# A change to a kernel

A Trainium2 kernel in raw Bass. Each change is traced through the code before it is run; then its result is given, and at the end why.

## The kernel

This version passes the check below. Parts that the changes do not touch are left out, as marked.

~~~python
from contextlib import ExitStack
import numpy as np
import concourse.bass as bass
from concourse import mybir
F32 = mybir.dt.float32
F32R = mybir.dt.float32r
ALU = mybir.AluOpType
ACT = mybir.ActivationFunctionType
AX = mybir.AxisListType
P = 128
N = 1024
D = 128
NT = N // P
HALF = 512
CHUNK = 512
E = 64
class Schedule:
    def __init__(self, keys):
        self.keys = keys
        self.tiles = -(-keys // P)
        self.chunks = -(-keys // CHUNK)
# ... lines 22 to 67 stand in the diff
        self.half_maxima = len(self.maxima[0])
        self.lead = []
    def units(self, chunks):
        out = []
        for c in chunks:
            keys = self.chunk_keys(c)
            if keys == CHUNK:
                out += [(t, 1, c, c, 0, CHUNK) for t in range(4)]
                continue
            at = 0
            if keys >= CHUNK // 2:
                out += [(t, 2, c, c, 0, CHUNK // 2) for t in (0, 2)]
                at = CHUNK // 2
# ... lines 81 to 91 left out
        return job[0] in ("Q", "K", "V") or job == ("M", 0)
    def job(self, p, job, end=False):
        return len(self.lead) + p * len(self.jobs) + (self.jobs_at_end if end else self.jobs).index(job)
# ... lines 95 to 98 left out
    def chunk_keys(self, c):
        return min(CHUNK, self.keys - c * CHUNK)
    def tile_keys(self, t):
        return min(P, self.keys - t * P)
    def step(self, p, half, t):
        return p * self.steps + half * self.tiles + t
    def reduced(self, p, half, kind, k=0):
# ... lines 106 to 108 left out
        at = {"two": k + (k // self.five if fives else 0), "five": (k + 1) * (self.five + 1) - 1,
# ... lines 110 to 115 left out
        self.p, self.par, self.hp = p, par, hp
        self.first = isinstance(p, int) and p == 0
# ... lines 118 to 129 left out
def attention(nc, held, name, pairs, keys, X, ident, w, bias, xt, src=None, C=P, src_in=None, scale=0.125):
    plan = Schedule(keys)
    TILES, CHUNKS, STEPS, ALT = plan.tiles, plan.chunks, plan.steps, plan.alt
    BUFS, GROUPS = plan.bufs, plan.groups
    ALT_KEYS = TILES * P - ALT * CHUNK
    ALT_END = keys - ALT * CHUNK
    with ExitStack() as ctx:
        def sb(n, shape, dt=F32):
            return ctx.enter_context(nc.sbuf_tensor(f"{name}_{n}", shape, dt))
        def sem(n):
            return held.enter_context(nc.semaphore(f"{name}_{n}"))
        if ALT:
            KHM, KLM = sb("KHM", [P, ALT * CHUNK], F32R), sb("KLM", [P, ALT * CHUNK], F32R)
        KHA = [sb(f"KHA{i}", [P, ALT_KEYS], F32R) for i in range(2)]
        KLA = [sb(f"KLA{i}", [P, ALT_KEYS], F32R) for i in range(2)]
        QH = [sb(f"QH{i}", [P, HALF], F32R) for i in range(4)]
# ... lines 146 to 152 stand in the diff
            WHOLE, FIVE, ODD = plan.pairs_of_tiles, plan.five, TILES % 2
            TWOS = sb("TWOS", [P, FIVE, 2, HALF - SPLIT])
            FIVES = sb("FIVES", [P, WHOLE // FIVE + ODD, 2, HALF - SPLIT])
        SH = [sb(f"SH{i}", [P, HALF], F32R) for i in range(2)]
        ONE = sb("ONE", [P, P], F32R)
        NM = sb("NM", [P, 4, 2, 64])
        MX = sb("MX", [P, 4, 2, plan.columns])
        OT = sb("OT", [P, HALF])
        RDEN = sb("RDEN", [P, HALF])
        WO = sb("WO", [P, D])
        ones = sb("ones", [P, P])
        BIAS = sb("BIAS", [P, D])
        def psum(n, banks):
            return ctx.enter_context(nc.psum_tensor(f"{name}_{n}", [P, 512 * banks], F32))
        S = [psum(f"S{i}", 2) for i in range(2)]
        XB = psum("XB", 2)
        O = psum("O", 1)
        SIDE = psum("SIDE", 1)
        filled, bias_in, bias_added = sem("filled"), sem("bias_in"), sem("bias_added")
        wq_in, wk_in, wv_in, wo_in = [sem(n) for n in ("wq_in", "wk_in", "wv_in", "wo_in")]
        side_done, side_act, side_free = sem("side_done"), sem("side_act"), sem("side_free")
        x_done, x_free, shift_ready = sem("x_done"), sem("x_free"), sem("shift_ready")
# ... lines 175 to 180 stand in the diff
        def high_parts(pair, job, end):
            if pair is None:
                return QK_LEAD.index(job) + 1
# ... lines 184 to 189 stand in the diff
            if plan.of_next(job):
                return pair.next()
            return pair.back() if job[0] in "DY" and job[1] == 1 else pair
        def absent(pair, job):
            return pair is not None and pair.first and job[0] in "DY" and job[1] == 1
        def side_jobs(half, group, place, end):
            job = plan.side[half].get((group, place))
            return [] if job is None or (end and plan.of_next(job)) else [job]
        def maxima_at(half, group, place, end):
            if end and half == 1:
                return []
# ... lines 201 to 207 stand in the diff
            if c + 1 < CHUNKS:
# ... lines 209 to 215 stand in the diff
        QK_JOBS = [j for j in plan.jobs if j[0] in "QK"]
        QK_END = [j for j in plan.jobs_at_end if j[0] in "QK"]
        def k_at(par, c):
# ... lines 219 to 224 stand in the diff
            return (XB, *S)[i % 3]
        with nc.Block() as block:
            @block.sync
            def _(sp):
                sp.dma_start(BIAS[:], bias.partition_broadcast(P)).then_inc(bias_in, 16)
                def load_q(p):
                    sp.dma_start(WQ[:], w[0][p, :, :]).then_inc(wq_in, 16)
                def load_k(p):
                    sp.dma_start(WK[0:C, :], w[1][p, :, :]).then_inc(wk_in, 16)
                def load_v(p):
                    sp.dma_start(WV[0:C, :], w[2][p, :, :]).then_inc(wv_in, 16)
                def load_o(p):
                    sp.dma_start(WO[:], w[3][p, :, :]).then_inc(wo_in, 16)
                load_q(0)
                load_k(0)
                load_v(0)
                load_o(0)
                def period(pair, two_more):
                    if pair.first:
                        sp.wait_ge(side_done, plan.lead.index(("Q", 1)) + 1)
                        load_q(1)
                        sp.wait_ge(side_done, plan.lead.index(("K", CHUNKS - 1)) + 1)
# ... lines 247 to 269 stand in the diff
                        period(Pair(1 + 2 * it, 1, it), True)
                        period(Pair(2 + 2 * it, 0, it + 1), True)
                period(pair_at(pairs - 3), True)
                period(pair_at(pairs - 2), False)
                sp.wait_ge(side_done, plan.job(pairs - 1, ("Y", 1), True) + 1)
                load_o(pairs - 1)
            @block.gpsimd
            def _(pool):
# ... lines 278 to 296 left out
                def add(pair, half, t):
                    if t == 0:
                        return
                    kp = plan.tile_keys(t)
                    tile = PR[:, (half * TILES + t) % BUFS, :, 0:SPLIT]
                    out = SUM[half][:, :, 0:SPLIT]
                    pool.wait_ge(p_done, plan.step(pair.p, half, t) + 1)
                    if t == 1:
                        if not pair.first:
                            if half == 0:
                                pool.wait_ge(side_done, plan.job(pair.p - 1, ("D", 0)) + 1)
                            else:
                                pool.wait_ge(side_done, plan.job(pair.p, ("D", 1)) + 1)
# ... lines 310 to 313 left out
                    pool.tensor_tensor(out[0:kp], out[0:kp], tile[0:kp], ALU.add).then_inc(summed, 1)
# ... lines 315 to 320 left out
            def _(act):
                def side(pair, job, end):
                    if job[0] not in ("Q", "K", "V"):
                        return
                    n = number(pair, job, end)
                    to = of_pair(pair, job)
                    act.wait_ge(side_done, n + 1)
                    if job[0] == "Q":
                        qh, _ = q_at(to.par, job[1])
# ... lines 330 to 352 stand in the diff
                    if half == 0:
                        act.wait_ge(side_done, plan.job(pair.p, ("Y", 1), end) + 1)
                    else:
                        act.wait_ge(side_done, plan.job(pair.p, ("Y", 0), end) + 1)
                    act.activation(OT[:], O[:], ACT.Copy).then_inc(evac, 1)
                def probabilities(pair, half, t):
                    u = half * TILES + t
                    g = plan.step(pair.p, half, t)
                    kp = plan.tile_keys(t)
                    act.wait_ge(s_done, g + 1)
                    if not (pair.first and u < BUFS):
                        act.wait_ge(pv_done, g - BUFS + 1)
# ... lines 365 to 367 left out
                        b_half, b_t = divmod(was, TILES)
                        if plan.wide and b_t < 2 * WHOLE:
                            act.wait_ge(reduced, plan.reduced(owner.p, b_half, "two", b_t // 2))
                        elif plan.wide:
                            act.wait_ge(reduced, plan.reduced(owner.p, b_half, "odd"))
                    act.activation(PR[0:kp, u % BUFS, :, :].rearrange("p h q -> p (h q)"), S[u % 2][0:kp, :], ACT.Exp)\
                       .then_inc(p_done, 1)
                for kind, job in LEAD:
                    if kind == "side":
                        side(None, job, False)
# ... lines 378 to 388 stand in the diff
                                if half:
                                    take_output(pair, 0, end)
                                elif not pair.first:
                                    take_output(pair.back(), 1, False)
                over_pairs(act, pairs, period)
                take_output(LAST, 1, True)
            @block.vector
            def _(dve):
                dve.wait_ge(bias_in, 16)
                dve.tensor_tensor(X[:], X[:], BIAS[:].unsqueeze(1).broadcast_to([P, NT, D]), ALU.add)\
                   .then_inc(bias_added, 1)
                def output(half, n):
                    dve.wait_ge(side_free, n)
                    xt = X[:, 4 * half:4 * half + 4, :].rearrange("p t d -> p (t d)")
                    dve.tensor_tensor(xt, SIDE[:], xt, ALU.add).then_inc(side_free, 1)
                def divide(pair, half, parts, end=False):
                    n = plan.job(pair.p, ("D", half), end)
                    for i in parts:
                        if i == 0:
                            dve.wait_ge(side_done, n + 1)
                        q = slice(i * P, (i + 1) * P)
                        if absent(pair, ("D", half)):
                            if i == 3:
                                dve.wait_ge(side_free, n)
                                dve.engine_nop().then_inc(side_free, 1)
                            continue
                        each = dve.reciprocal(RDEN[:, q], SIDE[:, q])
                        if i == 3:
                            each.then_inc(side_free, 1)
                def normalise(pair, half, end=False):
                    if absent(pair, ("D", half)):
                        return
                    to = of_pair(pair, ("D", half))
                    dve.wait_ge(side_free, plan.job(pair.p, ("D", half), end) + 1)
                    dve.wait_ge(evac, 2 * to.p + half + 1)
                    dve.tensor_tensor(OT[:], OT[:], RDEN[:], ALU.mult).then_inc(normal, 1)
                def side(pair, job, end):
                    kind = job[0]
                    n = number(pair, job, end)
                    to = of_pair(pair, job)
                    if kind in "VD":
                        return
                    if absent(pair, job):
                        dve.wait_ge(side_done, n + 1)
                        dve.wait_ge(side_free, n)
                        dve.engine_nop().then_inc(side_free, 1)
                        return
                    dve.wait_ge(side_done, n + 1)
                    if kind == "Q":
                        qh, ql = q_at(to.par, job[1])
                        dve.wait_ge(side_act, high_parts(pair, job, end))
# ... lines 440 to 449 stand in the diff
                    else:
# ... lines 451 to 456 stand in the diff
                    dve.tensor_reduce(MX[:, q:q + tiles, :, column], bank[:].rearrange("p (h k) -> p h k", h=2)
                                      [:, :, 0:tiles * m].rearrange("p h (q k) -> p q h k", q=tiles), AX.X, ALU.max)\
                       .then_inc(x_free, 1)
                def total(out, terms):
                    dve.tensor_reduce(out, terms.rearrange("p s h q -> p h q s"), AX.X, ALU.add).then_inc(reduced, 1)
                def sum_of_two(pair, half, group):
                    a, b = sorted((half * TILES + t) % BUFS for t in (2 * group, 2 * group + 1))
                    dve.wait_ge(p_done, plan.step(pair.p, half, 2 * group + 1) + 1)
                    if group % FIVE == 0 and not (pair.first and half == 0 and group == 0):
                        dve.wait_ge(reduced, plan.reduced(pair.p, half, "two", group) - 1)
                    total(TWOS[:, group % FIVE, :, :], PR[:, a:b + 1:b - a, :, SPLIT:HALF])
                    if group % FIVE == FIVE - 1:
                        dve.wait_ge(reduced, plan.reduced(pair.p, half, "five", group // FIVE) - 1)
                        total(FIVES[:, group // FIVE, :, :], TWOS[:])
                def sum_of_all(pair, half):
                    if ODD:
                        kp = plan.tile_keys(TILES - 1)
                        dve.wait_ge(p_done, plan.step(pair.p, half, TILES - 1) + 1)
                        dve.wait_ge(reduced, plan.reduced(pair.p, half, "odd") - 1)
                        dve.tensor_copy(FIVES[0:kp, WHOLE // FIVE, :, :],
                                        PR[0:kp, (half * TILES + TILES - 1) % BUFS, :, SPLIT:HALF]).then_inc(reduced, 1)
                    if not pair.first:
                        if half == 0:
                            dve.wait_ge(side_done, plan.job(pair.p - 1, ("D", 0)) + 1)
                        else:
                            dve.wait_ge(side_done, plan.job(pair.p, ("D", 1)) + 1)
                    dve.wait_ge(reduced, plan.reduced(pair.p, half, "all") - 1)
                    total(SUM[half][:, :, SPLIT:HALF], FIVES[:])
                def shift(count):
                    dve.wait_ge(x_free, count)
                    dve.tensor_reduce(NM[:, :, :, 0], MX[:], AX.X, ALU.max, negate=True).then_inc(shift_ready, 1)
                dve.wait_ge(filled, FILLS)
# ... lines 489 to 494 stand in the diff
                        side(None, job, False)
                def period(pair, end):
                    for half in range(2):
                        for group in range(GROUPS):
                            def maxima(place):
                                for i in maxima_at(half, group, place, end):
                                    maximum(plan.maximum(pair.p, half, i), XB, plan.maxima[half][i])
                            after = group - plan.division[half]
                            maxima(0)
                            if plan.wide and group:
                                sum_of_two(pair, half, group - 1)
                            if after == 1:
                                divide(pair, 1 - half, (2, 3), end)
                            if group == GROUPS - 1 and not (end and half):
                                shift(plan.maximum(pair.p, half, plan.half_maxima))
                            maxima(1)
                            if after == 0:
# ... lines 512 to 517 stand in the diff
                            for job in side_jobs(half, group, 1, end):
                                side(pair, job, end)
                        if plan.wide:
                            sum_of_all(pair, half)
                over_pairs(dve, pairs, period)
                n = plan.final_job(pairs, 0)
                dve.wait_ge(side_done, n + 1)
                dve.reciprocal(RDEN[:], SIDE[:]).then_inc(side_free, 1)
                dve.wait_ge(side_free, n + 1)
                dve.wait_ge(evac, 2 * pairs)
                dve.tensor_tensor(OT[:], OT[:], RDEN[:], ALU.mult).then_inc(normal, 1)
                dve.wait_ge(side_done, n + 2)
                output(1, n + 1)
            @block.tensor
            def _(pe):
# ... lines 533 to 550 left out
                def values(c, to, bank):
                    m = plan.chunk_keys(c)
                    last = None
                    pe.wait_ge(wv_in, 16 * (to.p + 1))
# ... lines 555 to 559 left out
                def side(pair, job, end):
                    kind = job[0]
                    n = number(pair, job, end)
                    to = of_pair(pair, job)
                    last = None
                    if pair is not None or n:
                        pe.wait_ge(side_free, n)
                    if absent(pair, job):
                        last = pe.matmul(SIDE[0:1, 0:1], ident[:, 0:1], ident[:, 0:1], start=True, stop=True)
                    elif kind == "Q":
                        pe.wait_ge(wq_in, 16 * (to.p + 1))
                        last = in_columns(SIDE[:], WQ[:], xt[:, job[1] * HALF:(job[1] + 1) * HALF])
                    elif kind == "K":
                        c, m = job[1], plan.chunk_keys(job[1])
                        pe.wait_ge(wk_in, 16 * (to.p + 1))
# ... lines 575 to 577 left out
                    elif kind == "M":
                        pe.wait_ge(shift_ready, 1 if pair is None else 2 * to.p + job[1] + 1)
# ... lines 580 to 582 left out
                    elif kind == "D":
                        pe.wait_ge(summed, plan.added(to.p, job[1], TILES - 1))
                        if plan.wide:
                            pe.wait_ge(reduced, plan.reduced(to.p, job[1], "all"))
                        last = denominators(job[1])
                    else:
                        pe.wait_ge(normal, 2 * to.p + job[1] + 1)
                        pe.wait_ge(wo_in, 16 * (to.p + 1))
                        last = outputs()
                    last.then_inc(side_done, 1)
                def maximum(pair, half, bank, unit):
                    q, tiles, c, _, first, m = unit
                    last = None
                    for t in range(tiles):
# ... lines 597 to 605 stand in the diff
                    pe.wait_ge(x_free, plan.maximum(pair.p, half, i))
                    if half == 1:
                        pe.wait_ge(side_free, plan.job(pair.p, ("K", unit[2])) + 1)
                    maximum(pair.next() if half else pair, 1 - half, XB, unit)
                def scores(pair, half, t, end):
# ... lines 611 to 616 stand in the diff
                            pe.wait_ge(side_free, len(plan.lead))
                        else:
                            pe.wait_ge(side_free, plan.job(pair.p - 1, ("M", 0)) + 1)
                    if not (pair.first and u < 2):
                        pe.wait_ge(p_done, g - 1)
                    qh, ql = q_at(pair.par, half)
# ... lines 623 to 634 stand in the diff
                    kp = plan.tile_keys(t)
                    if t == 0:
                        if half or not pair.first:
                            pe.wait_ge(evac, 2 * pair.p + half)
                        if half == 0 and pair.first:
                            pe.wait_ge(v_taken, CHUNKS)
# ... lines 641 to 647 stand in the diff
                if src_in is not None:
                    pe.wait_ge(*src_in)
                for kind, job in LEAD:
                    if kind == "side":
                        side(None, job, False)
                    elif kind == "V":
# ... lines 654 to 660 stand in the diff
                        pe.wait_ge(side_free, plan.lead.index(("K", unit[2])) + 1)
                        maximum(pair_at(0), 0, lead_bank(job), unit)
                def period(pair, end):
                    for half in range(2):
                        for group in range(GROUPS):
                            def maxima(place):
                                for i in maxima_at(half, group, place, end):
                                    next_maximum(pair, half, end, i)
                            def sides(place):
                                for job in side_jobs(half, group, place, end):
# ... lines 671 to 691 left out
                pe.wait_ge(side_free, n)
                pe.wait_ge(summed, plan.added(pairs - 1, 1, TILES - 1))
# ... lines 694 to 696 left out
                denominators(1).then_inc(side_done, 1)
                pe.wait_ge(wo_in, 16 * pairs)
                pe.wait_ge(normal, 2 * pairs)
                pe.wait_ge(side_free, n + 1)
                outputs().then_inc(side_done, 1)
# ... lines 702 to 707 left out
def layer_norm(nc, sems, name, eps, src, XH, XT, ident, load=None):
    with ExitStack() as ctx:
        def sb(n, shape, dt=F32):
            return ctx.enter_context(nc.sbuf_tensor(f"{name}_{n}", shape, dt))
# ... lines 712 to 719 left out
        with nc.Block() as block:
            if load is not None:
                @block.sync
                def _(sp):
                    for dst, dram in load:
                        sp.dma_start(dst, dram).then_inc(sems.loaded, 16)
            @block.vector
            def _(dve):
# ... lines 728 to 738 left out
                for t in range(NT):
                    dve.tensor_scalar(XH[:, t, :], src[:, t, :], MV[:, t, 0:1], RSTD[:, t:t + 1],
                                      ALU.subtract, ALU.mult).then_inc(sems.normed, 1)
# ... lines 742 to 744 left out
            def _(pool):
# ... lines 746 to 748 left out
            def _(pe):
# ... lines 750 to 755 left out
            def _(act):
                act.wait_ge(sems.turned, 2 * k + 2)
                act.activation(XT[:, 512:1024], T[1][:], ACT.Copy).then_inc(sems.copied, 1)
def small_attention(nc, held, name, ready, X, XT, ident, const, scale):
    QUADS, HEADS, DH = 4, 4, 8
    PERIODS, GROUPS = 2 * QUADS, NT
    SHIFT_ROW, AHEAD = 3 * DH, 4
# ... lines 763 to 765 left out
    with ExitStack() as ctx:
        def sb(n, shape, dt=F32):
            return ctx.enter_context(nc.sbuf_tensor(f"{name}_{n}", shape, dt))
        def sem(n):
            return held.enter_context(nc.semaphore(f"{name}_{n}"))
# ... lines 771 to 774 left out
        Q, K = sb("Q", [P, N]), sb("K", [P, N])
# ... lines 776 to 778 left out
        V = sb("V", [P, NT, 16, 32])
        PR = [sb(f"PR{i}", [P, HEADS, HALF]) for i in range(3)]
# ... lines 781 to 784 left out
        S = [psum(f"S{i}", 2) for i in range(2)]
        XB = psum("XB", 2)
        O, SIDE = psum("O", 1), psum("SIDE", 1)
        filled, projected, turned, split, v_turned, v_copied, pick_in, picked, packed = [
            sem(n) for n in ("filled", "projected", "turned", "split", "v_turned", "v_copied", "pick_in", "picked", "packed")]
        lead_done, lead_free, x_done, x_free, shift_ready = [
            sem(n) for n in ("lead_done", "lead_free", "x_done", "x_free", "shift_ready")]
        side_done, side_free, evac, inverted = [sem(n) for n in ("side_done", "side_free", "evac", "inverted")]
        s_done, p_done, pv_done, bias_added = [sem(n) for n in ("s_done", "p_done", "pv_done", "bias_added")]
# ... lines 794 to 796 left out
        jobs = {(-1, GROUPS - 1): ("M", 0)}
# ... lines 798 to 806 left out
        jobs[PERIODS, 2], jobs[PERIODS, 4], jobs[PERIODS, 6] = [(kind, PERIODS - 1) for kind in "TBY"]
        number = {job: n for n, (_, job) in enumerate(sorted(jobs.items()))}
        def unit(n):
# ... lines 810 to 812 left out
        def units_of(p, g):
            first = (p * GROUPS + g + 1) * AHEAD
            return [k for k in range(first, first + AHEAD) if UNITS + k < PERIODS * UNITS]
        with nc.Block() as block:
            @block.gpsimd
            def _(pool):
                pool.memset(V[:], 1.0).then_inc(filled, 1)
                pool.memset(NM[:], 0.0).then_inc(filled, 1)
            @block.tensor
            def _(pe):
# ... lines 823 to 829 left out
                def scores(out, p, t, c, j):
                    q, half = divmod(p, 2)
                    rows = QUARTER[j]
                    at = half * HALF + t * P
                    return pe.matmul(out, QS[q % 2][rows, at:at + P], KS[q % 2][rows, c * CHUNK:(c + 1) * CHUNK],
                                     start=True, stop=True)
                def maximum(k):
# ... lines 837 to 839 left out
                    if (t, c, j) == (0, 0, 0):
                        if p % 2 == 0:
                            pe.wait_ge(side_free, number["Q0", p // 2] + 1)
                        elif p > 1:
                            pe.wait_ge(side_free, number["Q1", p // 2] + 1)
                    scores(XB[:, halves(k % 2)], p, t, c, j).then_inc(x_done, 1)
                def side(job):
# ... lines 847 to 849 left out
                    if n:
                        pe.wait_ge(side_free, n)
# ... lines 852 to 871 left out
                    last.then_inc(side_done, 1)
                def tiles(p, t):
                    g = p * GROUPS + t
                    q, half = divmod(p, 2)
                    if t == 0:
                        pe.wait_ge(side_free, number["M", p] + 1)
                    for pair in range(2):
# ... lines 879 to 884 left out
                        last.then_inc(s_done, 1)
                def products(g):
# ... lines 887 to 893 left out
                    last.then_inc(pv_done, 1)
# ... lines 895 to 906 left out
                for half in range(2):
                    pe.wait_ge(split, 1 + half)
                    pe.wait_ge(turned, 7 if half == 0 else 11)
                    pick(KEYS, 0, half, (O, SIDE)[half][:]).then_inc(picked, 1)
                for half in range(2):
                    pe.wait_ge(split, 3 + half)
# ... lines 913 to 950 left out
            def _(dve):
                count = 0
                def step(instruction):
                    nonlocal count
                    count += 1
                    instruction.then_inc(turned, 1)
# ... lines 957 to 964 left out
                def low(out, x, high, half, by, splits):
                    h = halves(half)
                    dve.wait_ge(split, splits)
# ... lines 968 to 978 left out
                dve.tensor_tensor(X[:], X[:], BIAS[:].unsqueeze(1).broadcast_to([P, NT, D]), ALU.add).then_inc(bias_added, 1)
                for i in range(UNITS // 2):
                    _, t, c, j = unit(2 * i)
# ... lines 982 to 996 left out
                def side(job):
                    kind, of = job
                    n = number[job]
                    if kind == "M":
                        q, half = divmod(of, 2)
                        qs = QS[q % 2][:, halves(half)]
                        dve.wait_ge(side_done, n + 1)
                        dve.tensor_tensor(qs, SIDE[:], qs.bitcast(F32), ALU.add).then_inc(side_free, 1)
                    elif kind == "T":
                        by_head = SIDE[:].rearrange("p (j e) -> p j e", e=32)
                        dve.wait_ge(side_done, n + 1)
                        dve.reciprocal(RDEN[:], by_head[:, :, DH]).then_inc(inverted, 1)
                        dve.wait_ge(inverted, of + 1)
                        dve.tensor_tensor(OQ[:].rearrange("p (j e) -> p j e", e=32), by_head,
                                          RDEN[:].unsqueeze(2).broadcast_to([P, 16, 32]), ALU.mult).then_inc(side_free, 1)
                    elif kind == "Y":
                        xt = X[:, 4 * (of % 2):4 * (of % 2) + 4, :].rearrange("p t d -> p (t d)")
                        dve.wait_ge(side_done, n + 1)
                        if of < 2:
                            dve.wait_ge(bias_added, 1)
                        else:
                            dve.wait_ge(side_free, number["Y", of - 2] + 1)
                        dve.tensor_tensor(xt, SIDE[:], xt, ALU.add).then_inc(side_free, 1)
# ... lines 1020 to 1034 left out
            def _(act):
                def high(out, x, half, by, after):
                    h = halves(half)
                    act.wait_ge(turned, after)
                    act.activation(out[:, h], x[:, h], ACT.Copy, scale=by).then_inc(split, 1)
                def values(half):
                    act.wait_ge(v_turned, half + 1)
                    act.wait_ge(filled, 1)
                    act.activation(V[:, 4 * half:4 * half + 4, :, 0:DH].rearrange("p t h e -> p (t h) e"),
                                   XB[:, halves(half)].rearrange("p (h e) -> p h e", e=DH), ACT.Copy).then_inc(v_copied, 1)
                def keys(q, half, bank):
# ... lines 1046 to 1049 left out
                act.activation(PICK[:], PICK_IN[:, 0:4 * P], ACT.Copy).then_inc(pick_in, 1)
# ... lines 1051 to 1055 left out
                keys(0, 0, O[:]).then_inc(packed, 1)
                high(QH, Q, 0, scale, 10)
                act.wait_ge(picked, 2)
                keys(0, 1, SIDE[:]).then_inc(packed, 1)
# ... lines 1060 to 1063 left out
                def side(job):
                    kind, of = job
                    if kind[0] in "KQB":
                        act.wait_ge(side_done, number[job] + 1)
                    if kind[0] == "K":
                        keys(of, int(kind[1]), SIDE[:]).then_inc(side_free, 1)
# ... lines 1070 to 1093 left out
def experts(nc, held, name, count, gated, X, XH, XT, ident, dram, func, normed, prefetch=None):
# ... lines 1095 to 1097 left out
    with ExitStack() as ctx:
        def sb(n, shape, dt=F32):
            return ctx.enter_context(nc.sbuf_tensor(f"{name}_{n}", shape, dt))
        def sem(n):
            return held.enter_context(nc.semaphore(f"{name}_{n}"))
# ... lines 1103 to 1135 left out
        with nc.Block() as block:
            @block.sync
            def _(sp):
# ... lines 1139 to 1162 left out
            def _(pe):
# ... lines 1164 to 1210 left out
            def _(act):
# ... lines 1212 to 1230 left out
            def _(dve):
# ... lines 1232 to 1249 left out
                def wide(c):
# ... lines 1251 to 1269 left out
                    then(dve.scalar_tensor_tensor(R["rest"][:], R["one1"][:], -2.0, R["score"][:], ALU.mult, ALU.add))
# ... lines 1271 to 1279 left out
                    then(dve.scalar_tensor_tensor(R["rest"][:], R["one1"][:], -3e38, R["score"][:], ALU.mult, ALU.add))
# ... lines 1281 to 1334 left out
def load_context(nc, held, context, CTX):
    ctx_in = held.enter_context(nc.semaphore("ctx_in"))
    with nc.Block() as block:
        @block.scalar
        def _(act):
# ... lines 1340 to 1343 left out
def store(nc, X, out):
    with ExitStack() as ctx:
        stored = ctx.enter_context(nc.semaphore("stored"))
        with nc.Block() as block:
            @block.sync
            def _(sp):
# ... lines 1350 to 1354 left out
        def sb(n, shape, dt=F32):
            return ctx.enter_context(nc.sbuf_tensor(n, shape, dt))
# ... lines 1357 to 1411 left out
def lay_out(x):
# ... lines 1413 to 1415 left out
    def split(w, h):
# ... lines 1417 to 1479 left out
~~~

## The check

Each version is built for the chip and then run in the instruction-level simulator with its race detector on. The run must end, and the outputs must be finite and agree with the reference within bounds. A version can fail by a data race, a semaphore race, a deadlock, NaN or inf, wrong values, a read of memory that it has not written, or a refusal by the build. The simulator fills memory that was never written with NaN and refuses most reads of bytes that still belong to an earlier tile.

## Change 1, to the kernel above

~~~diff
--- before.py
+++ after.py
@@ -22,46 +22,40 @@
         self.steps = 2 * self.tiles
         self.wide = wide = keys > N
         self.bufs = 6 if wide else 8
-        self.split = HALF - 64 if wide else HALF
+        self.split = HALF - 96 if wide else HALF
         self.pairs_of_tiles = self.tiles // 2
         self.five = 5 if self.pairs_of_tiles > 5 else self.pairs_of_tiles
         assert self.pairs_of_tiles % self.five == 0
         self.groups = -(-self.tiles // 2)
         final = self.groups - 1
-        self.alt = self.chunks - 4 if wide else 0
+        self.alt = self.chunks - 2 if wide else 0
+        self.v_alt = self.chunks - 3 if wide else 0
+        self.whole = {t for c in (0, self.alt) for t in (4 * c, 4 * c + 1)}
         self.order = [*range(self.alt, self.chunks), *range(self.alt)]
         self.maxima = [self.units(range(self.chunks)), self.units(self.order)]
         self.places = [self.spread(units) for units in self.maxima]
         self.columns = max(unit[3] for unit in self.maxima[0]) + 1
         self.side = [{}, {}]
         if wide:
-            at = self.division = [2, 3]
-            for half in range(2):
-                self.side[half] = {(at[half], 0): ("D", 1 - half), (final, 0): ("M", 1 - half)}
-            for c in self.order:
-                first = min(g for (g, _), unit in zip(self.places[1], self.maxima[1]) if unit[2] == c)
-                g = first - 1
-                while (g, 0) in self.side[1] or g == at[1] + 1:
-                    g -= 1
-                if g >= 0:
-                    self.side[1][g, 0] = ("K", c)
-                else:
-                    self.side[0][final - 1, 0] = ("K", c)
-            for half, jobs in enumerate(([("Y", 1)], [("Y", 0), ("Q", 1)])):
-                g = at[half] + 2
-                for job in jobs:
-                    while (g, 0) in self.side[half]:
-                        g += 1
-                    self.side[half][g, 0] = job
-            free = [g for g in range(2, final) if (g, 0) not in self.side[0] and g != at[0] + 1]
-            jobs = [("V", c) for c in range(self.chunks)] + [("Q", 0)]
-            for i, job in enumerate(jobs):
-                self.side[0][free[i * (len(free) - 1) // (len(jobs) - 1)], 0] = job
+            self.division = [2, 2]
+            ends = {(2, 0): "D", (4, 1): "Y", (final, 0): "M"}
+            self.side = [{at: (kind, 1 - half) for at, kind in ends.items()} for half in range(2)]
+            self.side[0][7, 0] = ("Q", 0)
+            for i, c in enumerate(range(self.v_alt, self.chunks)):
+                self.side[0][10 + 3 * i, 0] = ("V", c)
+            self.side[0][final - 1, 0] = ("K", self.alt)
+            self.side[1][0, 0] = ("K", self.alt + 1)
+            self.side[1][1, 0] = ("K", 0)
+            for c in range(1, self.alt):
+                self.side[1][2 * c + 2, 0] = ("K", c)
+            for c in range(self.v_alt):
+                self.side[1][2 * c + 5, 0] = ("V", c)
+            self.side[1][final - 1, 0] = ("Q", 1)
         else:
             self.division = [1, 1]
-            self.side[0] = {(0, 0): ("Q", 0), (0, 1): ("K", 0), (1, 0): ("D", 1), (2, 0): ("K", 1), (2, 1): ("Q", 1),
+            self.side[0] = {(0, 0): ("Q", 0), (0, 1): ("V", 0), (1, 0): ("D", 1), (2, 0): ("K", 0), (2, 1): ("Q", 1),
                             (3, 0): ("Y", 1), (3, 1): ("M", 1)}
-            self.side[1] = {(0, 0): ("V", 0), (1, 0): ("D", 0), (2, 0): ("V", 1), (3, 0): ("Y", 0), (3, 1): ("M", 0)}
+            self.side[1] = {(0, 0): ("K", 1), (1, 0): ("D", 0), (2, 0): ("V", 1), (3, 0): ("Y", 0), (3, 1): ("M", 0)}
         self.jobs = [job for at in self.side for _, job in sorted(at.items())]
         assert len(set(self.jobs)) == len(self.jobs) == 6 + 2 * self.chunks + 2
         self.jobs_at_end = [job for job in self.jobs if not self.of_next(job)]
@@ -146,7 +140,13 @@
         QL = [sb(f"QL{i}", [P, HALF], F32R) for i in range(4)]
         WQ, WK, WV = sb("WQ", [P, P]), sb("WK", [P, P]), sb("WV", [P, P])
         SUM = [sb(f"SUM{i}", [P, 2, HALF]) for i in range(2)]
-        V = [sb(f"V{i}", [P, TILES, P]) for i in range(2)]
+        V_ALT = 4 * plan.v_alt
+        if V_ALT:
+            VM = sb("VM", [P, V_ALT, P])
+        VA = [sb(f"VA{i}", [P, TILES - V_ALT, P]) for i in range(2)]
+        KX = sb("KX", [P, keys], F32R)
+        K32 = sb("K32", [P, 3, 2 * P])
+        KD = sb("KD", [P, CHUNK])
         PR = sb("PR", [P, BUFS, 2, HALF])
         SPLIT = plan.split
         if plan.wide:
@@ -175,6 +175,7 @@
         s_done, p_done, pv_done, evac = sem("s_done"), sem("p_done"), sem("pv_done"), sem("evac")
         summed, reduced, v_made, v_taken, normal = [
             sem(n) for n in ("summed", "reduced", "v_made", "v_taken", "normal")]
+        k_high, k_low = sem("k_high"), sem("k_low")
         ROWS = [slice(0, 64), slice(64, 128)]
         LAST = pair_at(pairs - 1)
         FILLS = 5 + (5 if TILES * P > keys else 0)
@@ -184,6 +185,12 @@
             return len(QK_LEAD) + pair.p * len(QK_JOBS) + (QK_END if end else QK_JOBS).index(job) + 1
         def number(pair, job, end):
             return plan.lead.index(job) if pair is None else plan.job(pair.p, job, end)
+        def keys_made(pair, job):
+            if pair is None:
+                return job[1] + 1
+            return (pair.p + 1) * CHUNKS + [j for j in plan.jobs if j[0] == "K"].index(job) + 1
+        def staged(pair, job):
+            return 1 + (job[1] if pair is None else 1 - pair.par + plan.order.index(job[1])) % 2
         def of_pair(pair, job):
             if pair is None:
                 return pair_at(0)
@@ -201,7 +208,7 @@
             return [i for i, at in enumerate(plan.places[half]) if at == (group, place)]
         def steps_of(group):
             return range(2 * group, min(2 * group + 2, TILES))
-        LEAD = [("side", ("Q", 0)), ("side", ("K", 0)), ("side", ("Q", 1)), ("V", 0)]
+        LEAD = [("side", ("Q", 0)), ("side", ("K", 0)), ("side", ("Q", 1)), ("V", 0), ("low", 0)]
         for c in range(CHUNKS):
             mine = [("max", i) for i, unit in enumerate(plan.maxima[0]) if unit[2] == c]
             LEAD += mine[:2]
@@ -209,7 +216,7 @@
                 LEAD += [("side", ("K", c + 1))]
             LEAD += mine[2:]
             if c + 1 < CHUNKS:
-                LEAD += [("V", c + 1)]
+                LEAD += [("V", c + 1), ("low", c + 1)]
         LEAD += [("side", ("M", 0))]
         plan.lead = [job for kind, job in LEAD if kind == "side"]
         QK_LEAD = [j for j in plan.lead if j[0] in "QK"]
@@ -219,6 +226,16 @@
             if c >= ALT:
                 return KHA[par], KLA[par], (c - ALT) * CHUNK
             return KHM, KLM, c * CHUNK
+        def v_at(par, first, tiles):
+            if first < V_ALT:
+                return VM[:, first:first + tiles, :]
+            return VA[par][:, first - V_ALT:first - V_ALT + tiles, :]
+        def differences_before(half, group):
+            at = [(half, group - 1, k) for k in range(3)] if group else [(1 - half, GROUPS - 1, k) for k in range(3)]
+            jobs = [plan.side[h].get((g, k)) for h, g, k in at]
+            jobs = [job for job in jobs if job is not None and job[0] == "K"]
+            assert len(jobs) <= 1 and (group or not jobs)
+            return jobs
         def q_at(par, half):
             return QH[2 * par + half], QL[2 * par + half]
         def lead_bank(i):
@@ -247,23 +264,21 @@
                         load_k(1)
                         sp.wait_ge(v_made, CHUNKS)
                         load_v(1)
-                    if not plan.wide and two_more:
-                        sp.wait_ge(side_done, plan.job(pair.p, ("K", CHUNKS - 1)) + 1)
-                        load_k(pair.p + 2)
-                    if not pair.first:
-                        sp.wait_ge(side_done, plan.job(pair.p, ("Y", 1)) + 1)
-                        load_o(pair.p)
-                    if two_more:
-                        if not plan.wide:
-                            sp.wait_ge(side_done, plan.job(pair.p, ("Q", 1)) + 1)
-                            load_q(pair.p + 2)
-                        sp.wait_ge(side_done, plan.job(pair.p, ("V", CHUNKS - 1)) + 1)
-                        load_v(pair.p + 2)
-                        if plan.wide:
-                            sp.wait_ge(side_done, plan.job(pair.p, ("Q", 1)) + 1)
-                            load_q(pair.p + 2)
-                            sp.wait_ge(side_done, plan.job(pair.p, ("K", plan.order[-1])) + 1)
-                            load_k(pair.p + 2)
+                    last_of = {"q": ("Q", 1), "k": max((("K", c) for c in range(CHUNKS)), key=plan.jobs.index),
+                               "v": max((("V", c) for c in range(CHUNKS)), key=plan.jobs.index), "o": ("Y", 1)}
+                    for what in sorted(last_of, key=lambda w: plan.jobs.index(last_of[w])):
+                        if what == "o":
+                            if not pair.first:
+                                sp.wait_ge(side_done, plan.job(pair.p, ("Y", 1)) + 1)
+                                load_o(pair.p)
+                        elif two_more:
+                            sp.wait_ge(side_done, plan.job(pair.p, last_of[what]) + 1)
+                            if what == "q":
+                                load_q(pair.p + 2)
+                            elif what == "k":
+                                load_k(pair.p + 2)
+                            else:
+                                load_v(pair.p + 2)
                 period(pair_at(0), True)
                 if pairs > 4:
                     with sp.Fori(0, (pairs - 4) // 2) as it:
@@ -330,23 +345,32 @@
                         act.activation(qh[:], SIDE[:], ACT.Copy, scale=scale).then_inc(side_act, 1)
                     elif job[0] == "K":
                         c, m = job[1], plan.chunk_keys(job[1])
-                        kh, _, at = k_at(to.par, c)
-                        if pair is not None and c < ALT:
-                            act.wait_ge(s_done, plan.step(pair.p, 1, 4 * c + 3) + 1)
-                        act.activation(kh[:, at:at + m], SIDE[:, 0:m], ACT.Copy).then_inc(side_act, 1)
+                        act.activation(KX[:, c * CHUNK:c * CHUNK + m], SIDE[:, 0:m], ACT.Copy)
+                        parts = min(m // (2 * P), 2)
+                        act.activation(K32[:, 0:staged(pair, job) * (parts - 1) + 1:staged(pair, job), :],
+                                       SIDE[:, 0:parts * 2 * P].rearrange("p (b k) -> p b k", k=2 * P), ACT.Copy)                           .then_inc(side_act, 1)
                     else:
-                        if not pair.first:
+                        if job[1] < plan.v_alt:
+                            act.wait_ge(pv_done, plan.step(pair.p, 1, 4 * job[1] + 3) + 1)
+                        elif not pair.first:
                             act.wait_ge(pv_done, plan.step(pair.p, 0, 0))
                         take_v(job[1], to, SIDE).then_inc(side_free, 1)
+                def high_part(pair, job):
+                    c, m = job[1], plan.chunk_keys(job[1])
+                    kh, _, at = k_at(of_pair(pair, job).par, c)
+                    if pair is not None and c < ALT:
+                        act.wait_ge(s_done, plan.step(pair.p, 1, 4 * c + 3) + 1)
+                    act.wait_ge(side_free, number(pair, job, False) + 1)
+                    act.activation(kh[:, at:at + m], KD[:, 0:m], ACT.Copy).then_inc(k_high, 1)
                 def take_v(c, to, bank):
                     m = plan.chunk_keys(c)
                     whole, rest = divmod(m, P)
                     t0 = c * CHUNK // P
-                    copy = act.activation(V[to.par][:, t0:t0 + whole, :],
+                    copy = act.activation(v_at(to.par, t0, whole),
                                           bank[:, 0:whole * P].rearrange("p (t e) -> p t e", e=P), ACT.Copy)
                     if rest:
-                        copy = act.activation(V[to.par][0:rest, t0 + whole, :], bank[0:rest, whole * P:(whole + 1) * P],
-                                              ACT.Copy)
+                        copy = act.activation(v_at(to.par, t0 + whole, 1)[0:rest, 0, :],
+                                              bank[0:rest, whole * P:(whole + 1) * P], ACT.Copy)
                     return copy
                 def take_output(pair, half, end):
                     act.wait_ge(pv_done, plan.step(pair.p, half, TILES - 1) + 1)
@@ -378,11 +402,16 @@
                     elif kind == "V":
                         act.wait_ge(v_made, job + 1)
                         take_v(job, pair_at(0), O).then_inc(v_taken, 1)
+                    elif kind == "low":
+                        high_part(None, ("K", job))
                 def period(pair, end):
                     for half in range(2):
                         for group in range(GROUPS):
                             for t in steps_of(group):
                                 probabilities(pair, half, t)
+                            if not end:
+                                for job in differences_before(half, group):
+                                    high_part(pair, job)
                             for job in side_jobs(half, group, 0, end) + side_jobs(half, group, 1, end):
                                 side(pair, job, end)
                             if group == 0:
@@ -440,10 +469,17 @@
                         dve.scalar_tensor_tensor(ql[:], SIDE[:], scale, qh[:].bitcast(F32), ALU.mult, ALU.subtract)\
                            .then_inc(side_free, 1)
                     elif kind == "K":
-                        m = plan.chunk_keys(job[1])
-                        kh, kl, at = k_at(to.par, job[1])
+                        c, m = job[1], plan.chunk_keys(job[1])
+                        here = staged(pair, job)
+                        two, rest = slice(0, 2 * P), slice(2 * P, m)
+                        if pair is not None or c:
+                            dve.wait_ge(k_low, keys_made(pair, job) - 1)
                         dve.wait_ge(side_act, high_parts(pair, job, end))
-                        dve.tensor_tensor(kl[:, at:at + m], SIDE[:, 0:m], kh[:, at:at + m].bitcast(F32), ALU.subtract)\
+                        if 4 * c in plan.whole:
+                            dve.tensor_copy(KD[:, two], SIDE[:, two])
+                        else:
+                            dve.tensor_tensor(KD[:, two], SIDE[:, two], K32[:, 3 - here, :], ALU.subtract)
+                        dve.tensor_tensor(KD[:, rest], SIDE[:, rest], K32[:, 0, 0:m - 2 * P], ALU.subtract)\
                            .then_inc(side_free, 1)
                     elif kind == "M":
                         dve.tensor_copy(SH[job[1]][:], SIDE[:]).then_inc(side_free, 1)
@@ -451,6 +487,12 @@
                         if pair.first:
                             dve.wait_ge(bias_added, 1)
                         output(job[1], n)
+                def low_part(pair, job):
+                    m = plan.chunk_keys(job[1])
+                    kh, kl, at = k_at(of_pair(pair, job).par, job[1])
+                    dve.wait_ge(k_high, keys_made(pair, job))
+                    dve.tensor_tensor(kl[:, at:at + m], KD[:, 0:m], kh[:, at:at + m].bitcast(F32), ALU.subtract)\
+                       .then_inc(k_low, 1)
                 def maximum(n, bank, unit):
                     q, tiles, _, column, _, m = unit
                     dve.wait_ge(x_done, n + 1)
@@ -489,6 +531,8 @@
                 for kind, job in LEAD:
                     if kind == "max":
                         maximum(job, lead_bank(job), plan.maxima[0][job])
+                    elif kind == "low":
+                        low_part(None, ("K", job))
                     elif kind == "side":
                         if job[0] == "M":
                             shift(plan.half_maxima)
@@ -512,6 +556,9 @@
                                 divide(pair, 1 - half, (0, 1), end)
                             if after == 1:
                                 normalise(pair, 1 - half, end)
+                            if not end:
+                                for job in differences_before(half, group):
+                                    low_part(pair, job)
                             for job in side_jobs(half, group, 0, end):
                                 side(pair, job, end)
                             maxima(2)
@@ -597,9 +644,9 @@
                         for h in range(2):
                             out = bank[:, h * 512 + t * m:h * 512 + (t + 1) * m]
                             qh, _ = q_at(pair.par, half)
-                            kh, _, at = k_at(pair.par, c)
-                            last = pe.matmul(out, qh[ROWS[h], (q + t) * P:(q + t + 1) * P],
-                                             kh[ROWS[h], at + first:at + first + m], start=True, stop=True)
+                            k = c * CHUNK + first
+                            last = pe.matmul(out, qh[ROWS[h], (q + t) * P:(q + t + 1) * P], KX[ROWS[h], k:k + m],
+                                             start=True, stop=True)
                     last.then_inc(x_done, 1)
                 def next_maximum(pair, half, end, i):
                     unit = plan.maxima[half][i]
@@ -611,6 +658,8 @@
                     u = half * TILES + t
                     g = plan.step(pair.p, half, t)
                     if t == 0:
+                        if half == 0:
+                            pe.wait_ge(k_low, CHUNKS * (pair.p + 1))
                         if half:
                             pe.wait_ge(side_free, plan.job(pair.p, ("M", 1), end) + 1)
                         elif pair.first:
@@ -623,12 +672,14 @@
                     kh, kl, at = k_at(pair.par, t * P // CHUNK)
                     k = slice(at + t * P % CHUNK, at + t * P % CHUNK + P)
                     terms = [(kh[:, k], qh[:]), (kl[:, k], qh[:]), (kh[:, k], ql[:])]
-                    terms.append((ONE[:], SH[half][:]))
+                    if t in plan.whole:
+                        terms.append((ONE[:], SH[half][:]))
                     last = None
                     for i, (stat, mov) in enumerate(terms):
                         for h in range(2):
                             last = pe.matmul(S[u % 2][:, h * 512:(h + 1) * 512], stat[ROWS[h], :], mov[ROWS[h], :],
-                                             start=i == 0, stop=i == len(terms) - 1)
+                                             start=i == 0 and t in plan.whole, stop=i == len(terms) - 1,
+                                             skip_group_check=t not in plan.whole)
                     last.then_inc(s_done, 1)
                 def product(pair, half, t):
                     u = half * TILES + t
@@ -641,7 +692,7 @@
                     pe.wait_ge(p_done, plan.step(pair.p, half, t) + 1)
                     last = None
                     for h in range(2):
-                        last = pe.matmul(O[ROWS[h], :], V[pair.par][0:kp, t, ROWS[h]], PR[0:kp, u % BUFS, h, :],
+                        last = pe.matmul(O[ROWS[h], :], v_at(pair.par, t, 1)[0:kp, 0, ROWS[h]], PR[0:kp, u % BUFS, h, :],
                                          start=t == 0, stop=t == TILES - 1)
                     last.then_inc(pv_done, 1)
                 pe.wait_ge(filled, FILLS)
@@ -654,7 +705,7 @@
                         if job:
                             pe.wait_ge(v_taken, job)
                         values(job, pair_at(0), O).then_inc(v_made, 1)
-                    else:
+                    elif kind == "max":
                         if job >= 3:
                             pe.wait_ge(x_free, job - 2)
                         unit = plan.maxima[0][job]
~~~

### Trace

1. The hunks in order.
   - Schedule: `split` becomes 416, `alt` becomes chunks-2, `v_alt` and `whole` are new, and the side-job tables are rewritten.
   - Buffers: V becomes VM/VA; KX, K32 and KD are added.
   - Semaphores `k_high`, `k_low`; helpers `keys_made`, `staged`, `v_at`, `differences_before`.
   - LEAD gains "low" entries. The sync loads are sorted by job.
   - ACT: K jobs fill KX and K32, `high_part` fills kh from KD, and V jobs gain a wait.
   - DVE: K jobs write KD, and `low_part` writes kl.
   - PE: maxima read KX. `scores` omits the shift and `start` outside `whole`. `product` reads `v_at`.

2. Wide job table. Do the fixed groups 10, 13, 16 fit? The length of `keys` is not printed. With 40 tiles: groups 20, final 19, chunks 10, alt 8, v_alt 7.
   - Half 0 holds D at 2, Y at (4,1), Q0 at 7, V7..V9 at 10, 13, 16, K8 at 18, M at 19.
   - Half 1 holds K9 at 0, K0 at 1, D at 2, K1..K7 at 4..16 even, V0..V6 at 5..17 odd, Y at (4,1), Q1 at 18, M at 19.
   - That is 8+20=28, and the assert wants 6+20+2=28.
   - A length of 41 tiles would put V7 on Q1 at group 19. No printed line selects that length, so this remains a risk.

3. What the scores now compute. Tile t uses `S[u % 2]`, so t and t-2 share a bank pair within a half, whatever the parity of TILES. Tile 0 runs with start=True and the ONE/SH term. Tile 2 runs without start over kh/kl holding a difference, so the bank becomes S0 + q(K2-K0), with the shift carried. The Trainium skill's PSUM page says first_mm sets the bits of its columns and later matmuls add where the bit is set; ACT reads do not alter them. Both 512-column halves are started in tiles 0, 1, 32, 33. The algebra holds if KD is the right difference.

4. Is KD right? For m=512, `rest` is SIDE minus `K32[:, 0]`, giving tiles 2,3 minus 0,1. `two` subtracts `K32[:, 3 - here]`, the previous chunk's last two tiles. In the lead `here` is 1+c%2: chunk 0 stores slot 1; chunk 1 has here=2 and reads slot 1. In a period the order is 8,9,0,..,7 with indices 0..9. For par 0, K8 uses slot 2, K9 uses slot 1 and reads 2, K0 is whole, and K1 (index 3) uses 1 and reads 2, which K0 (index 2) wrote. The ACT slice `0:here*(parts-1)+1:here` gives {0,1} or {0,2}. A last chunk shorter than 512 with parts=1 writes only slot 0; its successor is chunk 0, which is whole. The two-chunk case: K0 takes slot 2, K1 takes slot 1 and reads 2. Correct.

5. K32 overwrite. Could ACT overwrite K32 while DVE reads it? ACT waits `side_done, n + 1`; PE issued job n after `side_free, n`; and DVE raises side_free on its second subtraction, last on its in-order queue. Closed.

6. KD reuse. DVE waits `k_low, keys_made - 1` before writing KD. That low part waited for `k_high`, raised by ACT's read of KD. Lead: K1 waits for 1, supplied by ("low", 0), earlier in LEAD. Period: pair 0's K8 waits 10+0*10+1-1=10, the lead's total. K9 at half 1 group 0 is followed at group 1 by `low_part(K9)` before `side(K0)`. K7 at 16 gets its low part at 17. No K sits in the final group, so the assert in `differences_before` holds. No cycle.

7. kh/kl overwrite. KHM chunk c is still needed by pair p, half 1. `high_part` waits s_done to step(p,1,4c+3)+1. K0: written at group 2, after probabilities 4 and 5, so tile 3 is scored. K7 at group 17 needs tile 31, while ACT is at tile 35. kl follows through `k_high`. KHA of the other parity was last read by pair p-1. Pair p+1's first score waits `k_low, CHUNKS*(p+2)`, all of its low parts. Closed.

8. KX is a single buffer where alternate buffers used to serve. Does K8 at half 0 group 18 overwrite keys that the current pair's half-1 maxima read? ACT writes after side_done of K8, and the Trainium skill's TensorE page has matmuls complete in program order, so any maximum issued before the K8 job is finished. About 40 units are processed in order by group 19's first place, two a group, putting chunk 8 (units 32-35) near groups 15-17. `spread` is left out, so the exact groups are not confirmed. In the narrow case eight units must finish by group 3; chunk 0's four fall near groups 0-1, with K0 at group 2. K9 and K1 wait until half 1, safe. On the new pair's side, `next_maximum` waits side_free of its K job. That covers ACT's KX write through side_act. For K1..K7, chunk c is needed near group 2c+4 or slightly earlier, and K c is issued at 2c+2.

9. V storage. VM chunk c waits `pv_done, step(p,1,4c+3)+1`; V0 at group 5 needs product 3, V6 at 17 needs product 27. VA waits for all of pair p-1. Narrow V0 now sits at half 0 (0,1); its wait matches the pv_done demand of `take_output` that ACT meets in the same group, and PE needs that V0's side_free only at D in group 1. The next pair's readers pass through M0's side_free, which follows every V. The product loop's full order is left out.

10. D and division. Both wide D jobs sit at group 2, and the final `divide` parts run at group 3, where no side job exists. Y at (4,1) follows normalise. Loads wait for each weight's last job in `plan.jobs`, then refill: narrow q, o, k, v is increasing in job number. Sound.

11. Operands and space. K32 subtraction has one PSUM and one SBUF input; KD is fp32 and kh is written as F32R by ACT. For 40 tiles, V falls from 40 to 26 KiB and K high/low from 56 to 48, while KX adds 20, K32 and KD add 5, and TWOS/FIVES about 2.3; net growth is near 5 KiB. The full total cannot be formed because outer tensors are left out.

12. Numerics. The chain for chunks 0-7 is at most 15 additions per bank, each of a split difference of fp32 keys; errors stay near fp32 rounding of the logits.

13. Forecast. No fault is certain. The riskiest new access is the KX overwrite by K8, closed by PE program order into `side_done` provided the maxima are spread evenly; the KD reuse is closed by `dve.wait_ge(k_low, ...)`. The remaining doubts are hidden placement and SBUF space. A pass is expected.

Verdict before the run: it passes the check (chance of passing: 73 in 100).

### Result

The version passed the check. It also gave the right result on a Trainium2 chip.

## Why change 1 passed

A near version failed with a data race:

~~~text
RaceCondition: Single-core race (core 0)
WRITE(a0_KX) without proper synchronization with prior op READ(a0_KX) which is PE instruction #79, but this WRITE is only synchronized with PE instructions through #78.
Prior Instruction I-1783 :  PE Matmult wait:S[a0_x_free]>=11 out=[dt.float32@a0_XB_set:[[1024, 128], [1, 512]]] in=[dt.float32r@a0_KX_set:[[1024, 64], [1, 512]], dt.float32r@a0_QH1_set+384:[[512, 64], [1, 128]]] start_tensor_calc=True stop_tensor_calc=True tile_size=(64, 128) tile_position=(0, 0) 
[cut]
~~~

From that version to this one:

~~~diff
--- before.py
+++ after.py
@@ -54,7 +54,7 @@
         else:
             self.division = [1, 1]
-            self.side[0] = {(0, 0): ("Q", 0), (0, 1): ("K", 0), (1, 0): ("D", 1), (2, 0): ("K", 1), (2, 1): ("Q", 1),
+            self.side[0] = {(0, 0): ("Q", 0), (0, 1): ("V", 0), (1, 0): ("D", 1), (2, 0): ("K", 0), (2, 1): ("Q", 1),
                             (3, 0): ("Y", 1), (3, 1): ("M", 1)}
-            self.side[1] = {(0, 0): ("V", 0), (1, 0): ("D", 0), (2, 0): ("V", 1), (3, 0): ("Y", 0), (3, 1): ("M", 0)}
+            self.side[1] = {(0, 0): ("K", 1), (1, 0): ("D", 0), (2, 0): ("V", 1), (3, 0): ("Y", 0), (3, 1): ("M", 0)}
         self.jobs = [job for at in self.side for _, job in sorted(at.items())]
         assert len(set(self.jobs)) == len(self.jobs) == 6 + 2 * self.chunks + 2
@@ -679,5 +679,6 @@
                         for h in range(2):
                             last = pe.matmul(S[u % 2][:, h * 512:(h + 1) * 512], stat[ROWS[h], :], mov[ROWS[h], :],
-                                             start=i == 0 and t in plan.whole, stop=i == len(terms) - 1)
+                                             start=i == 0 and t in plan.whole, stop=i == len(terms) - 1,
+                                             skip_group_check=t not in plan.whole)
                     last.then_inc(s_done, 1)
                 def product(pair, half, t):
~~~

The easiest break is the single `KX`. It serves the half-1 maxima of the current pair, while the K jobs refill it with the next pair's keys.

In the passing table `(2, 0): ("K", 0)` comes late in half 0, and `("K", 1)` opens half 1. ACT writes `KX` only after `act.wait_ge(side_done, n + 1)`. That covers every matmul issued up to the K job, because the TensorE page says matmuls complete in program order.

The near version had `(0, 1): ("K", 0)`. Its message names a PE read of `a0_KX` at the first 512 columns with `a0_QH1_set+384` and `x_free>=11`. With two chunks there are eight lead maxima, so 11 is unit 3 of the next set: chunk 0, query tile 3, half 1 of the first pair. The write was ordered only through PE #78 and the read is #79, so the K job likely ended at #78 and the maximum followed it.

The ordering rule comes from the code plus the skill page; the missing order comes from the message. V 0 now takes the early place, and its overwrite is held by the `pv_done` wait. The added `skip_group_check` plays no part in this message. No run isolates it.

The trace in hindsight. The forecast was right. Step 8 decided it: it asks whether a K job can overwrite keys that half-1 maxima still read, and it places narrow chunk 0's four units near groups 0-1 "with K0 at group 2". The near message confirms that this spacing is what matters. Step 13 ranks the wide K8 case first, while the run shown broke on narrow K0, which step 8 also covers. The 28 jobs, the staging slots, the `k_low` value 10, the 15 additions and the net growth near 5 KiB recount correctly. Steps 8 and 9 rested on the left-out `spread` and product loop, and steps 2, 11 and 12 on an assumed 40 tiles. The pass settles placement, space and accuracy for the lengths checked; 41 tiles is not run.

To carry over. When double-buffered keys become one buffer, list the last reader of each chunk in issue order and check that the refill job comes after it on the engine whose semaphore gates the overwrite. Do so for the short schedule as well as the long one.
